# Staging of the gather indices for the embedding-row gathers: engine that does it, point in the program, and the semaphores around it

A Trainium2 kernel in raw Bass, reviewed for correctness before it was run.

## The reference

~~~python
import numpy as np
import jax
import jax.numpy as jnp
def _softmax(x, axis=-1):
    return jax.nn.softmax(x, axis=axis)
def _gelu(x):
    return jax.nn.gelu(x, approximate=True)
def _silu(x):
    return jax.nn.silu(x)
def _sigmoid(x):
    return jax.nn.sigmoid(x)
def _layernorm(x, axis=-1, eps=1e-05):
    m = jnp.mean(x, axis=axis, keepdims=True)
    v = jnp.var(x, axis=axis, keepdims=True)
    return (x - m) / jnp.sqrt(v + eps)
def _scatter_add(tgt, idx, src, axis=0):
    return tgt.at[idx].add(src)
def _segment_sum(src, seg, n):
    return jax.ops.segment_sum(src, seg, n)
kernel_name = 'mk_rec_standalone_d1_rec_r8_fe6721'
def setup_inputs(seed: int=0):
    np.random.seed(seed)
    _w = jnp.asarray
    def _rec_inputs():
        import jax
        import jax.numpy as jnp
        _rk = jax.random.key(seed)
        r_idx = jax.random.randint(jax.random.fold_in(_rk, 1), (512, 16, 20), 0, 12500, jnp.int32)
        return r_idx
    r_idx = _rec_inputs()
    def _L0_rec_setup():
        import jax, jax.numpy as jnp
        import numpy as np
        NUM_TABLES = 16
        VOCAB = 12500
        EMBED_DIM = 64
        MLP_DIMS = [NUM_TABLES * EMBED_DIM, 512, 256, 1]
        key = jax.random.key(seed)
        k_idx, k_emb, *k_mlp = jax.random.split(key, 2 + 2 * (len(MLP_DIMS) - 1))
        idx = jax.random.randint(k_idx, (1024, NUM_TABLES, 20), 0, VOCAB, dtype=jnp.int64 if jax.config.read('jax_enable_x64') else jnp.int32)
        emb = jax.random.normal(k_emb, (NUM_TABLES, VOCAB, EMBED_DIM), dtype=jnp.float32) * 0.01
        Ws, bs = ([], [])
        for i, (d0, d1) in enumerate(zip(MLP_DIMS, MLP_DIMS[1:])):
            Ws.append(jax.random.normal(k_mlp[2 * i], (d0, d1), dtype=jnp.float32) * (1.0 / np.sqrt(d0)))
            bs.append(jax.random.normal(k_mlp[2 * i + 1], (d1,), dtype=jnp.float32) * 0.01)
        return {'idx': idx, 'emb': emb, 'W0': Ws[0], 'b0': bs[0], 'W1': Ws[1], 'b1': bs[1], 'W2': Ws[2], 'b2': bs[2]}
    _L0_rec_all = _L0_rec_setup()
    _L0_rec_in = {k: v for k, v in _L0_rec_all.items() if k in ('emb', 'W0', 'b0', 'W1', 'b1', 'W2', 'b2')}
    del _L0_rec_all
    return {'r_idx': r_idx, 'L0_rec_emb': _L0_rec_in['emb'], 'L0_rec_W0': _L0_rec_in['W0'], 'L0_rec_b0': _L0_rec_in['b0'], 'L0_rec_W1': _L0_rec_in['W1'], 'L0_rec_b1': _L0_rec_in['b1'], 'L0_rec_W2': _L0_rec_in['W2'], 'L0_rec_b2': _L0_rec_in['b2']}
def reference(r_idx, L0_rec_emb, L0_rec_W0, L0_rec_b0, L0_rec_W1, L0_rec_b1, L0_rec_W2, L0_rec_b2):
    import jax
    import jax.numpy as jnp
    def _L0_rec_ref(idx, emb, W0, b0, W1, b1, W2, b2):
        import jax, jax.numpy as jnp
        import numpy as np
        NUM_TABLES = 16
        VOCAB = 12500
        EMBED_DIM = 64
        MLP_DIMS = [NUM_TABLES * EMBED_DIM, 512, 256, 1]
        pooled = jax.vmap(lambda w, i: w[i].mean(axis=1), in_axes=(0, 1), out_axes=1)(emb, idx)
        B = pooled.shape[0]
        cat = pooled.reshape(B, -1)
        h = jax.nn.relu(cat @ W0 + b0)
        h = jax.nn.relu(h @ W1 + b1)
        out = h @ W2 + b2
        return out[:, 0]
    y = _L0_rec_ref(r_idx, L0_rec_emb, L0_rec_W0, L0_rec_b0, L0_rec_W1, L0_rec_b1, L0_rec_W2, L0_rec_b2)
    return y
_drawn_inputs = setup_inputs
def setup_inputs(seed=0):
    import zlib
    import numpy as np
    out = dict(_drawn_inputs(seed))
    spreads = {}
    factors = {}
    for name, (base, spread) in spreads.items():
        noise = np.random.default_rng([zlib.crc32(name.encode()), seed]).standard_normal(out[name].shape)
        drawn = base * np.exp(spread * noise) if base else spread * noise
        out[name] = jnp.asarray(drawn.astype(out[name].dtype))
    for name, factor in factors.items():
        out[name] = (out[name] * factor).astype(out[name].dtype)
    return out
~~~

## The kernel before

This version passed the check below.

~~~python
from contextlib import ExitStack
import concourse.bass as bass
from concourse import mybir
ALU = mybir.AluOpType
ACT = mybir.ActivationFunctionType
F32 = mybir.dt.float32
I32 = mybir.dt.int32
U32 = mybir.dt.uint32
BF16 = mybir.dt.bfloat16
F8E3 = mybir.dt.float8e3
P = 128
F8E3_ONE = 64.0
def embedding_bags_mlp(nc, r_idx, emb, W0, b0, W1, b1, W2, b2, out):
    B, T, J = r_idx.shape
    _, V, D = emb.shape
    H0, H1 = W0.shape[1], W1.shape[1]
    M0, M1 = H0 // P, H1 // P
    BT = B // P
    TD = 10
    TU = TD // 2
    TG = T - TD
    C = TG // 2
    G = C * BT
    JS = J // 2
    SLOT_ROWS = 2 * JS
    CH = -(-V // P)
    CH += CH % 2
    PC = 14
    NP = CH // PC
    F = 3
    Y = -(-B // (4 * F))
    YP = Y + Y % 2
    X = 2 * Y
    BH = F * X
    BS = 5
    STEPS = -(-Y // BS)
    ACT_STEPS = (3, 6)
    DVE_STEPS = STEPS - len(ACT_STEPS)
    SPLIT_AFTER = ((0, 2, 4, 6), (4, 6))
    assert 2 * D == P and B % P == 0 and TG % 2 == 0 and TD % 2 == 0 and NP * PC == CH and PC % 2 == 0
    assert J < 32 and F * J <= 60 and BS * CH <= 512 and BH <= 512 and 2 * BH >= B
    assert (TD - 1) * V + CH * P <= T * V and V * T < 2 ** 24 and G >= TD
    assert STEPS <= 2 * NP
    SHIFT = 17
    MUL = 2 ** SHIFT // CH
    assert MUL * V < 2 ** 24 and all(v // CH - (v * MUL >> SHIFT) in (0, 1) for v in range(V))
    R6 = 2 * F
    MUL6, SHIFT6 = 10923, 16
    assert all(b // R6 == b * MUL6 >> SHIFT6 for b in range(B)) and R6 == 6
    emb_rows = emb.rearrange("t v d -> (t v) d")
    with ExitStack() as ctx:
        def sb(name, shape, dt):
            return ctx.enter_context(nc.sbuf_tensor(name, shape, dt))
        def psum(name):
            return ctx.enter_context(nc.psum_tensor(name, [P, 512], F32))
        def sem(name):
            return ctx.enter_context(nc.semaphore(name))
        counts = [sb(f"counts{hb}", [P, X, CH], I32) for hb in range(2)]
        count_bytes = [c[:].rearrange("p x h -> p (x h)").bitcast(F8E3)
                       .rearrange("p (x h f) -> p x h f", h=CH, f=4) for c in counts]
        values = sb("values", [P, 3, PC * D], F32)
        values_hi = [values[:, k, :].bitcast(BF16).rearrange("p (n w) -> p n w", w=2)[:, :, 1] for k in range(3)]
        rest = sb("rest", [P, 2, PC * D], F32)
        rest_hi = [rest[:, k, :].bitcast(BF16).rearrange("p (n w) -> p n w", w=2)[:, :, 1] for k in range(2)]
        hi_mid = sb("hi_mid", [P, NP, PC, 2, D], BF16)
        lo = sb("lo", [P, NP, PC * D], BF16)
        onehot_q = sb("onehot_q", [P, P, YP], BF16)
        onehot_h = sb("onehot_h", [P, CH, YP], BF16)
        number = sb("number", [P, P, YP], BF16)
        index_q = sb("index_q", [P, TD, 2 * YP], BF16)
        index_h = sb("index_h", [P, TD, 2 * YP], BF16)
        worth = sb("worth", [P, 1], F32)
        part_sum = sb("part_sum", [P, 2, BH], F32)
        dense_sum = sb("dense_sum", [P, TD // 2 * 2 * BH], F32)
        rows = sb("rows", [P, 2, JS, 2 * D], F32)
        slot_sum = sb("slot_sum", [P, 2, 2 * D], F32)
        gathered_sum = sb("gathered_sum", [P, G * P], F32)
        identity = sb("identity", [P, P], F32)
        idx_in = sb("idx_in", [P, BT, T * J], I32)
        idx_rows = sb("idx_rows", [P, G * 2 * SLOT_ROWS], I32)
        idx_now = sb("idx_now", [P, 2, SLOT_ROWS], I32)
        part_no = sb("part_no", [P, 4], I32)
        part_f = sb("part_f", [P, 4], F32)
        bag_no = sb("bag_no", [P, 3, BT], I32)
        bag_f = sb("bag_f", [P, 2, BT], F32)
        residue = sb("residue", [P, BT, R6], F32)
        y_no = sb("y_no", [P, 2 * YP], F32)
        n_no = sb("n_no", [P, P], F32)
        choose_y = sb("choose_y", [P, BT, 2 * YP], BF16)
        w1 = sb("w1", [P, M0, H1], F32)
        w2 = sb("w2", [P, M1], F32)
        bias0 = sb("bias0", [P, M0], F32)
        bias1 = sb("bias1", [P, M1], F32)
        bias2 = sb("bias2", [1, 1], F32)
        y = sb("y", [1, B], F32)
        NI = BT * TD * J
        early = counts[1][:].rearrange("p x h -> p (x h)")
        int_a, int_b, int_c, int_d = (early[:, k * NI:(k + 1) * NI] for k in range(4))
        val_q, val_h = (early[:, (4 + k) * NI:(5 + k) * NI].bitcast(F32)
                        .rearrange("p (n t j) -> p n t j", n=BT, t=TD) for k in range(2))
        NS = BT * TD * P
        spread_words = counts[0][:].rearrange("p x h -> p (x h)")[:, 0:NS]
        spread = [spread_words[:, k * NS // 2:(k + 1) * NS // 2].bitcast(BF16)
                  .rearrange("p (n t c) -> p n t c", n=BT, t=TD) for k in range(2)]
        assert 6 * NI <= X * CH and NS <= X * CH
        late = counts[0][:].rearrange("p x h -> p (x h)").bitcast(F32)
        w0_dense = late[:, 0:TU * H0].rearrange("p (t n) -> p t n", n=H0)
        w0_gathered = late[:, TU * H0:(TU + C) * H0].rearrange("p (c n) -> p c n", n=H0)
        assert (TU + C) * H0 <= X * CH
        hidden = hi_mid[:].rearrange("p k c a d -> p (k c a d)").bitcast(F32)
        h0 = hidden[:, 0:M0 * B].rearrange("p (m b) -> p m b", b=B)
        h1 = hidden[:, M0 * B:(M0 + M1) * B].rearrange("p (m b) -> p m b", b=B)
        assert (M0 + M1) * B <= CH * D
        ps_sum = [psum(f"ps_sum{hb}") for hb in range(2)]
        ps_count = [[psum(f"ps_count{k}_{g}") for g in range(2)] for k in range(2)]
        ps_bag = psum("ps_bag")
        ps_y = psum("ps_y")
        ps_h0 = [ps_count[0][0], ps_count[0][1], ps_count[1][0], ps_count[1][1]]
        assert M0 == 4 and M1 == 2
        idx_landed = sem("idx_landed")
        numbers_made = sem("numbers_made")
        zeroed = sem("zeroed")
        identity_made = sem("identity_made")
        pads_zeroed = sem("pads_zeroed")
        gather_idx_made = sem("gather_idx_made")
        idx_copied = sem("idx_copied")
        group_opened = sem("group_opened")
        landed = [sem(f"landed{s}") for s in range(2)]
        slot_summed = sem("slot_summed")
        bag_summed = sem("bag_summed")
        bag_free = sem("bag_free")
        dve_step = sem("dve_step")
        qh_made = sem("qh_made")
        choice_made = sem("choice_made")
        spread_q_made = sem("spread_q_made")
        spread_h_made = sem("spread_h_made")
        turned = sem("turned")
        index_q_made = sem("index_q_made")
        index_h_made = sem("index_h_made")
        number_made = sem("number_made")
        worth_made = sem("worth_made")
        piece_landed = [sem(f"piece_landed{k}") for k in range(NP)]
        piece_used = sem("piece_used")
        rest_made = sem("rest_made")
        lo_made = sem("lo_made")
        hi_made = sem("hi_made")
        mid_made = sem("mid_made")
        onehot_h_made = sem("onehot_h_made")
        onehot_h_weighed = sem("onehot_h_weighed")
        onehot_q_made = sem("onehot_q_made")
        counted = sem("counted")
        kept = [sem("kept_act"), sem("kept_dve")]
        half_summed = sem("half_summed")
        part_kept = sem("part_kept")
        half_kept = sem("half_kept")
        pe_gate = sem("pe_gate")
        weights_landed = sem("weights_landed")
        w0_landed = sem("w0_landed")
        h0_summed = sem("h0_summed")
        h0_ready = sem("h0_ready")
        h1_summed = sem("h1_summed")
        h1_ready = sem("h1_ready")
        y_summed = sem("y_summed")
        y_ready = sem("y_ready")
        out_landed = sem("out_landed")
        def table_piece(t, k):
            v = emb_rows[bass.ds(t * V, P * CH), :] if not isinstance(t, int) else emb_rows[t * V:t * V + P * CH, :]
            return v.rearrange("(p h) d -> p (h d)", h=CH)[:, k * PC * D:(k + 1) * PC * D]
        block = ctx.enter_context(nc.Block())
        @block.sync
        def _(sp):
            sp.dma_start(idx_in[:], r_idx.rearrange("(n p) t j -> p n (t j)", p=P)).then_inc(idx_landed, 16)
            def load_piece(t, k):
                if k == 0 and not (isinstance(t, int) and t == 0):
                    for taken in (rest_made, hi_made):
                        sp.wait_ge(taken, NP * t)
                elif k >= 3 or not (isinstance(t, int) and t == 0):
                    for taken in (rest_made, hi_made):
                        sp.wait_ge(taken, NP * t + k - 2)
                sp.dma_start(values[:, k % 3, :], table_piece(t, k)).then_inc(piece_landed[k], 16)
            for k in range(3):
                load_piece(0, k)
            sp.dma_start(w1[:], W1.rearrange("(c p) n -> p c n", p=P)).then_inc(weights_landed, 16)
            with nc.allow_non_contiguous_dma(reason="a few hundred values, once"):
                sp.dma_start(bias0[:], b0.rearrange("(c p) -> p c", p=P)).then_inc(weights_landed, 16)
                sp.dma_start(bias1[:], b1.rearrange("(c p) -> p c", p=P)).then_inc(weights_landed, 16)
                sp.dma_start(w2[:], W2.rearrange("(c p) n -> p (c n)", p=P)).then_inc(weights_landed, 16)
            sp.dma_start(bias2[:], b2.rearrange("(a n) -> a n", a=1)).then_inc(weights_landed, 16)
            for k in range(3, NP):
                load_piece(0, k)
            with sp.Fori(1, TD) as t:
                for k in range(NP):
                    load_piece(t, k)
            sp.wait_ge(half_summed, TD)
            for a in range(2):
                sp.dma_start(w0_dense[a * D:(a + 1) * D, :, :],
                             W0[a * TU * D:(a + 1) * TU * D].rearrange("(t p) n -> p t n", p=D)).then_inc(w0_landed, 16)
            sp.dma_start(w0_gathered, W0[TD * D:T * D].rearrange("(c p) n -> p c n", p=P)).then_inc(w0_landed, 16)
            sp.wait_ge(y_ready, 2)
            sp.dma_start(out.rearrange("(a n) -> a n", a=1), y[:]).then_inc(out_landed, 16)
            sp.wait_ge(out_landed, 16)
        @block.gpsimd
        def _(pool):
            nc.gpsimd.iota(bag_no[:, 0, :], [[P, BT]], base=0, channel_multiplier=1).then_inc(numbers_made, 1)
            nc.gpsimd.iota(part_no[:, 0:1], [[0, 1]], base=0, channel_multiplier=1).then_inc(numbers_made, 1)
            nc.gpsimd.iota(y_no[:], [[Y, 2], [1, YP]], base=0, channel_multiplier=0,
                           allow_small_or_imprecise_dtypes=True).then_inc(numbers_made, 1)
            nc.gpsimd.iota(n_no[:], [[1, P]], base=0, channel_multiplier=0,
                           allow_small_or_imprecise_dtypes=True).then_inc(numbers_made, 1)
            for k in range(2):
                for g in range(2):
                    nc.gpsimd.memset(spread[k][:, :, :, 64 * g + F * J:64 * g + 64], 0.0).then_inc(pads_zeroed, 1)
            nc.gpsimd.memset(identity[:], 0.0).then_inc(zeroed, 1)
            pool.wait_ge(zeroed, 1)
            nc.gpsimd.affine_select(out=identity[:], in_=identity[:], compare_op=ALU.not_equal, fill=1.0,
                                    base=0, pattern=[[-1, P]], channel_multiplier=1).then_inc(identity_made, 1)
            pool.wait_ge(gather_idx_made, TG)
            with pool.Fori(0, G) as i:
                for s in range(2):
                    pool.wait_ge(slot_summed, 2 * i + s + 1)
                    nc.gpsimd.tensor_copy(idx_now[:, s, :],
                                          idx_rows[:, bass.ds((2 * i + s) * SLOT_ROWS, SLOT_ROWS)]).then_inc(idx_copied, 1)
                    pool.wait_ge(idx_copied, 2 * i + s + 1)
                    pool.sem_inc(group_opened, 1)
                    for a in range(2):
                        for j in range(JS):
                            nc.gpsimd.indirect_dma_start(
                                rows[:, s, j, a * D:(a + 1) * D], None, emb_rows,
                                bass.IndirectOffsetOnAxis(
                                    ap=idx_now[:, s, a * JS + j:a * JS + j + 1].bitcast(U32), axis=0),
                            ).then_inc(landed[s], 16)
        @block.vector
        def _(dve):
            dve.wait_ge(idx_landed, 16)
            gi = idx_rows[:].rearrange("p (c n s a j) -> p c n s a j", c=C, n=BT, s=2, a=2)
            for t in range(TG):
                nc.vector.tensor_scalar(
                    gi[:, t // 2, :, :, t % 2, :],
                    idx_in[:, :, (TD + t) * J:(TD + t + 1) * J].rearrange("p n (s j) -> p n s j", s=2),
                    float((TD + t) * V), None, ALU.add).then_inc(gather_idx_made, 1)
            dense = idx_in[:, :, 0:TD * J]
            a3, b3, c3, d3 = (x.rearrange("p (n i) -> p n i", n=BT) for x in (int_a, int_b, int_c, int_d))
            nc.vector.tensor_scalar(a3, dense, float(MUL), None, ALU.mult).then_inc(dve_step, 1)
            dve.wait_ge(dve_step, 1)
            nc.vector.tensor_scalar(b3, a3, SHIFT, None, ALU.logical_shift_right).then_inc(dve_step, 1)
            dve.wait_ge(dve_step, 2)
            nc.vector.scalar_tensor_tensor(out=c3, in0=b3, scalar=float(-CH), in1=dense,
                                           op0=ALU.mult, op1=ALU.add).then_inc(dve_step, 1)
            dve.wait_ge(dve_step, 3)
            nc.vector.tensor_scalar(d3, c3, float(CH), None, ALU.is_ge).then_inc(dve_step, 1)
            dve.wait_ge(dve_step, 4)
            flat_q, flat_h = (x.rearrange("p n t j -> p (n t j)") for x in (val_q, val_h))
            nc.vector.scalar_tensor_tensor(out=flat_h, in0=int_d, scalar=float(-CH), in1=int_c,
                                           op0=ALU.mult, op1=ALU.add).then_inc(qh_made, 1)
            nc.vector.tensor_tensor(flat_q, int_b, int_d, ALU.add).then_inc(qh_made, 1)
            dve.wait_ge(numbers_made, 4)
            nc.vector.tensor_scalar(bag_no[:, 1, :], bag_no[:, 0, :], float(MUL6), None, ALU.mult).then_inc(dve_step, 1)
            dve.wait_ge(dve_step, 5)
            nc.vector.tensor_scalar(bag_no[:, 2, :], bag_no[:, 1, :], SHIFT6, None,
                                    ALU.logical_shift_right).then_inc(dve_step, 1)
            dve.wait_ge(dve_step, 6)
            nc.vector.tensor_copy(bag_f[:, 0, :], bag_no[:, 2, :]).then_inc(dve_step, 1)
            nc.vector.scalar_tensor_tensor(out=bag_f[:, 1, :], in0=bag_no[:, 2, :], scalar=float(-R6),
                                           in1=bag_no[:, 0, :], op0=ALU.mult, op1=ALU.add).then_inc(dve_step, 1)
            dve.wait_ge(dve_step, 8)
            for r in range(R6):
                nc.vector.tensor_scalar(residue[:, :, r], bag_f[:, 1, :], float(r), None,
                                        ALU.is_equal).then_inc(choice_made, 1)
            for n in range(BT):
                nc.vector.tensor_scalar(choose_y[:, n, :], y_no[:], bag_f[:, 0, n:n + 1], None,
                                        ALU.is_equal).then_inc(choice_made, 1)
            dve.wait_ge(qh_made, 2)
            dve.wait_ge(choice_made, R6 + BT)
            for n in range(BT):
                for r in range(R6):
                    c = 64 * (r // F) + J * (r % F)
                    nc.vector.tensor_scalar(spread[0][:, n, :, c:c + J], val_q[:, n, :, :], residue[:, n, r:r + 1],
                                            None, ALU.mult).then_inc(spread_q_made, 1)
            nc.vector.tensor_scalar(part_no[:, 1:2], part_no[:, 0:1], 63, None, ALU.bitwise_and).then_inc(dve_step, 1)
            dve.wait_ge(dve_step, 9)
            for f in (1, 2):
                nc.vector.tensor_scalar(part_f[:, f:f + 1], part_no[:, 1:2], float(J * f), float(256 ** f - 256 ** (f - 1)),
                                        ALU.is_ge, ALU.mult).then_inc(dve_step, 1)
            dve.wait_ge(dve_step, 11)
            nc.vector.scalar_tensor_tensor(out=worth[:], in0=part_f[:, 1:2], scalar=1.0, in1=part_f[:, 2:3],
                                           op0=ALU.add, op1=ALU.add).then_inc(worth_made, 1)
            def split(t, k):
                dve.wait_ge(piece_landed[k], 16 * t + 16)
                if k >= 2:
                    dve.wait_ge(mid_made, NP * t + k - 1)
                elif not isinstance(t, int) or t > 0:
                    dve.wait_ge(mid_made, NP * t)
                nc.vector.tensor_tensor(rest[:, k % 2, :], values[:, k % 3, :], values_hi[k % 3],
                                        ALU.subtract).then_inc(rest_made, 1)
                dve.wait_ge(rest_made, NP * t + k + 1)
                dve.wait_ge(piece_used, NP * t + k + 1)
                nc.vector.tensor_tensor(lo[:, k, :], rest[:, k % 2, :], rest_hi[k % 2],
                                        ALU.subtract).then_inc(lo_made, 1)
            def sum_slot(g, s):
                dve.wait_ge(landed[s], 16 * SLOT_ROWS * g + 16 * SLOT_ROWS)
                if not isinstance(g, int) or g > 0:
                    dve.wait_ge(bag_summed, g)
                nc.vector.tensor_reduce(slot_sum[:, s, :], rows[:, s, :, :].rearrange("p j e -> p e j"),
                                        axis=mybir.AxisListType.X, op=ALU.add).then_inc(slot_summed, 1)
            def one_hots(t, hb):
                if not (isinstance(t, int) and t == 0 and hb == 0):
                    dve.wait_ge(counted, (2 * t + hb) * STEPS)
                def of(index, n):
                    v = index[:, bass.ds(t, 1), hb * YP:(hb + 1) * YP] if not isinstance(t, int) \
                        else index[:, t:t + 1, hb * YP:(hb + 1) * YP]
                    return v.to_broadcast([P, n, YP])
                nc.vector.tensor_tensor(onehot_h[:], number[:, 0:CH, :], of(index_h, CH),
                                        ALU.is_equal).then_inc(onehot_h_made, 1)
                nc.vector.tensor_tensor(onehot_q[:], number[:], of(index_q, P),
                                        ALU.is_equal).then_inc(onehot_q_made, 1)
            def keep(t, hb, s):
                if s in ACT_STEPS:
                    return
                n = min(BS, Y - s * BS)
                dve.wait_ge(counted, (2 * t + hb) * STEPS + s + 1)
                nc.vector.tensor_copy(counts[hb][:, 2 * s * BS + 1:2 * (s * BS + n):2, :],
                                      ps_count[s % 2][1][:, 0:n * CH].rearrange("p (y h) -> p y h", h=CH)
                                      ).then_inc(kept[1], 1)
            def keep_sum(t, hb, upper):
                dve.wait_ge(part_kept, 2 * t + hb + 1)
                at = (2 * (t - TU * upper) + hb) * BH
                where = slice(D * upper, D * upper + D)
                dst = dense_sum[where, bass.ds(at, BH)] if not isinstance(t, int) else dense_sum[where, at:at + BH]
                nc.vector.scalar_tensor_tensor(out=dst, in0=ps_sum[hb][0:D, 0:BH], scalar=F8E3_ONE / J,
                                               in1=part_sum[D:P, hb, :], op0=ALU.mult, op1=ALU.add
                                               ).then_inc(half_kept, 1)
            dve.wait_ge(turned, 2)
            for k in range(2):
                nc.vector.tensor_copy(index_q[:, k * TD // 2:(k + 1) * TD // 2, :],
                                      ps_count[0][k][:, 0:TD * YP].rearrange("p (t y) -> p t y", y=2 * YP)
                                      ).then_inc(index_q_made, 1)
            dve.wait_ge(index_q_made, 2)
            dve.wait_ge(index_h_made, 2)
            dve.wait_ge(number_made, 1)
            one_hots(0, 0)
            for k in range(3):
                split(0, k)
            for s in range(STEPS):
                keep(0, 0, s)
            one_hots(0, 1)
            sum_slot(0, 0)
            sum_slot(0, 1)
            def table_steps(t, upper, last):
                for s in range(STEPS):
                    keep(t, 1, s)
                    if s in SPLIT_AFTER[0]:
                        split(t, 3 + SPLIT_AFTER[0].index(s))
                if not last:
                    one_hots(t + 1, 0)
                sum_slot(t + 1, 0)
                keep_sum(t, 0, upper)
                if not last:
                    for s in range(STEPS):
                        keep(t + 1, 0, s)
                        if s in SPLIT_AFTER[1]:
                            split(t + 1, SPLIT_AFTER[1].index(s))
                    one_hots(t + 1, 1)
                    split(t + 1, 2)
                sum_slot(t + 1, 1)
                keep_sum(t, 1, upper)
            with dve.Fori(0, TU) as t:
                table_steps(t, 0, False)
            with dve.Fori(TU, TD - 1) as t:
                table_steps(t, 1, False)
            table_steps(TD - 1, 1, True)
            for g in range(TD + 1, G):
                sum_slot(g, 0)
                sum_slot(g, 1)
        @block.scalar
        def _(act):
            act.sem_inc(slot_summed, 2)
            act.sem_inc(bag_free, 1)
            act.sem_inc(half_kept, 2)
            act.sem_inc(piece_used, NP)
            act.wait_ge(numbers_made, 4)
            nc.scalar.activation(number[:], n_no[:].rearrange("p (n a) -> p n a", a=1).to_broadcast([P, P, YP]),
                                 ACT.Copy).then_inc(number_made, 1)
            act.wait_ge(qh_made, 2)
            act.wait_ge(choice_made, R6 + BT)
            for n in range(BT):
                for r in range(R6):
                    c = 64 * (r // F) + J * (r % F)
                    nc.scalar.activation(spread[1][:, n, :, c:c + J], val_h[:, n, :, :], ACT.Copy,
                                         scale=residue[:, n, r:r + 1]).then_inc(spread_h_made, 1)
            act.wait_ge(turned, 4)
            for k in range(2):
                nc.scalar.activation(index_h[:, k * TD // 2:(k + 1) * TD // 2, :],
                                     ps_count[1][k][:, 0:TD * YP].rearrange("p (t y) -> p t y", y=2 * YP),
                                     ACT.Copy).then_inc(index_h_made, 1)
            def weigh(t, hb):
                act.wait_ge(onehot_h_made, 2 * t + hb + 1)
                nc.scalar.activation(onehot_h[:], onehot_h[:], ACT.Copy, scale=worth[:, 0:1]).then_inc(onehot_h_weighed, 1)
            def split(t, k):
                act.wait_ge(piece_landed[k], 16 * t + 16)
                act.wait_ge(piece_used, NP * t + k + 1)
                nc.scalar.activation(hi_mid[:, k, :, 0, :], values_hi[k % 3].rearrange("p (c d) -> p c d", d=D),
                                     ACT.Copy).then_inc(hi_made, 1)
                act.wait_ge(rest_made, NP * t + k + 1)
                nc.scalar.activation(hi_mid[:, k, :, 1, :], rest_hi[k % 2].rearrange("p (c d) -> p c d", d=D),
                                     ACT.Copy).then_inc(mid_made, 1)
            def keep(t, hb, s):
                n = min(BS, Y - s * BS)
                act.wait_ge(counted, (2 * t + hb) * STEPS + s + 1)
                for g in range(2 if s in ACT_STEPS else 1):
                    last = nc.scalar.activation(counts[hb][:, 2 * s * BS + g:2 * (s * BS + n) - 1 + g:2, :],
                                                ps_count[s % 2][g][:, 0:n * CH].rearrange("p (y h) -> p y h", h=CH),
                                                ACT.Copy)
                last.then_inc(kept[0], 1)
            def keep_sum(t, hb):
                if hb == 0:
                    act.wait_ge(half_summed, t + 1)
                else:
                    act.wait_ge(piece_used, NP * t + 2 * NP)
                act.wait_ge(half_kept, 2 * t + hb + 1)
                nc.scalar.activation(part_sum[D:P, hb, :], ps_sum[hb][D:P, 0:BH], ACT.Copy,
                                     scale=F8E3_ONE / J).then_inc(part_kept, 1)
            def keep_bag(g):
                act.wait_ge(bag_summed, g + 1)
                dst = gathered_sum[:, bass.ds(g * P, P)] if not isinstance(g, int) else gathered_sum[:, g * P:(g + 1) * P]
                nc.scalar.activation(dst, ps_bag[:, 0:P], ACT.Copy, scale=1.0 / J).then_inc(bag_free, 1)
            act.wait_ge(worth_made, 1)
            weigh(0, 0)
            for k in range(3):
                split(0, k)
            for s in range(STEPS):
                keep(0, 0, s)
            weigh(0, 1)
            def table_steps(t, last):
                for s in range(STEPS):
                    keep(t, 1, s)
                    if s in SPLIT_AFTER[0]:
                        split(t, 3 + SPLIT_AFTER[0].index(s))
                if not last:
                    weigh(t + 1, 0)
                keep_bag(t)
                keep_sum(t, 0)
                if not last:
                    for s in range(STEPS):
                        keep(t + 1, 0, s)
                        if s in SPLIT_AFTER[1]:
                            split(t + 1, SPLIT_AFTER[1].index(s))
                    weigh(t + 1, 1)
                    split(t + 1, 2)
                keep_sum(t, 1)
            with act.Fori(0, TD - 1) as t:
                table_steps(t, False)
            table_steps(TD - 1, True)
            def layers(n, b0_, b1_):
                for m in range(M0):
                    act.wait_ge(h0_summed, n * M0 + m + 1)
                    nc.scalar.activation(h0[:, m, b0_:b1_], ps_h0[m][:, b0_:b1_], ACT.Relu,
                                         bias=bias0[:, m:m + 1]).then_inc(h0_ready, 1)
                for m in range(M1):
                    act.wait_ge(h1_summed, n * M1 + m + 1)
                    nc.scalar.activation(h1[:, m, b0_:b1_], ps_sum[m][:, b0_:b1_], ACT.Relu,
                                         bias=bias1[:, m:m + 1]).then_inc(h1_ready, 1)
                act.wait_ge(y_summed, n + 1)
                nc.scalar.activation(y[:, b0_:b1_], ps_y[0:1, b0_:b1_], ACT.Identity, bias=bias2[:]).then_inc(y_ready, 1)
            act.wait_ge(weights_landed, 16 * 5)
            for g in range(TD, G - 1):
                keep_bag(g)
            layers(0, 0, B - P)
            keep_bag(G - 1)
            layers(1, B - P, B)
        @block.tensor
        def _(pe):
            for kind, made in ((0, spread_q_made), (1, spread_h_made)):
                pe.wait_ge(pads_zeroed, 4)
                pe.wait_ge(choice_made, R6 + BT)
                pe.wait_ge(made, BT * R6)
                for t in range(TD):
                    bank = ps_count[kind][t // (TD // 2)]
                    at = t % (TD // 2) * 2 * YP
                    for n in range(BT):
                        last = nc.tensor.matmul(bank[:, at:at + 2 * YP], spread[kind][:, n, t, :], choose_y[:, n, :],
                                                start=(n == 0), stop=(n == BT - 1))
                    if t % (TD // 2) == TD // 2 - 1:
                        last.then_inc(turned, 1)
            def count(t, hb, s):
                n = min(BS, Y - s * BS)
                if s == 0:
                    pe.wait_ge(onehot_h_weighed, 2 * t + hb + 1)
                    pe.wait_ge(onehot_q_made, 2 * t + hb + 1)
                if s >= 2:
                    pe.wait_ge(kept[0], (2 * t + hb) * STEPS + s - 1)
                    pe.wait_ge(kept[1], (2 * t + hb) * DVE_STEPS + s - 1 - sum(x <= s - 2 for x in ACT_STEPS))
                for yy in range(n):
                    for g in range(2):
                        last = nc.tensor.matmul(ps_count[s % 2][g][:, yy * CH:(yy + 1) * CH],
                                                onehot_q[64 * g:64 * g + F * J, :, s * BS + yy],
                                                onehot_h[64 * g:64 * g + F * J, :, s * BS + yy],
                                                start=True, stop=True)
                last.then_inc(counted, 1)
            def turn_bags(g):
                pe.wait_ge(slot_summed, 2 * g + 4)
                pe.wait_ge(bag_free, g + 1)
                for s in range(2):
                    last = nc.tensor.matmul(ps_bag[:, 0:P], slot_sum[:, s, :], identity[:],
                                            start=(s == 0), stop=(s == 1))
                last.then_inc(bag_summed, 1)
            def half(t, hb, following):
                for k, steps in zip(kept, (STEPS, DVE_STEPS)):
                    pe.wait_ge(k, (2 * t + hb + 1) * steps)
                    pe.sem_inc(pe_gate, 1)
                pe.wait_ge(half_kept, 2 * t + hb + 1)
                pe.sem_inc(pe_gate, 1)
                for k in range(NP):
                    if following is not None and 2 * k < STEPS:
                        count(*following, 2 * k)
                    if hb == 0:
                        for made in (mid_made, lo_made):
                            pe.wait_ge(made, NP * t + k + 1)
                            pe.sem_inc(pe_gate, 1)
                    for c in range(PC):
                        nc.tensor.matmul(ps_sum[hb][:, 0:BH], hi_mid[:, k, c, :, :].rearrange("p a d -> p (a d)"),
                                         count_bytes[hb][:, :, k * PC + c, 0:F],
                                         start=(k == 0 and c == 0), stop=False)
                    if following is not None and 2 * k + 1 < STEPS:
                        count(*following, 2 * k + 1)
                    if hb == 0 and k == NP - 2:
                        turn_bags(t)
                    for c in range(PC):
                        odd = c % 2
                        last = nc.tensor.matmul(ps_sum[hb][odd * D:(odd + 1) * D, 0:BH], lo[:, k, c * D:(c + 1) * D],
                                                count_bytes[hb][:, :, k * PC + c, 0:F],
                                                start=False, stop=(k == NP - 1 and c >= PC - 2))
                    if hb == 1:
                        last.then_inc(piece_used, 1)
                    elif k == NP - 1:
                        last.then_inc(half_summed, 1)
            pe.wait_ge(index_q_made, 2)
            pe.wait_ge(index_h_made, 2)
            pe.wait_ge(identity_made, 1)
            for s in range(STEPS):
                count(0, 0, s)
            with pe.Fori(0, TD - 1) as t:
                half(t, 0, (t, 1))
                half(t, 1, (t + 1, 0))
            half(TD - 1, 0, (TD - 1, 1))
            half(TD - 1, 1, None)
            pe.wait_ge(w0_landed, 16 * 3)
            pe.wait_ge(half_kept, 2 * TD + 2)
            for m in range(M0):
                for t in range(TU):
                    nc.tensor.matmul(ps_h0[m][:, 0:B], w0_dense[:, t, m * P:(m + 1) * P],
                                     dense_sum[:, t * 2 * BH:t * 2 * BH + B], start=(t == 0), stop=False)
            def add_group(g):
                c, n = g // BT, g % BT
                pe.wait_ge(bag_free, g + 2)
                for m in range(M0):
                    last = nc.tensor.matmul(ps_h0[m][:, n * P:(n + 1) * P], w0_gathered[:, c, m * P:(m + 1) * P],
                                            gathered_sum[:, g * P:(g + 1) * P], start=False, stop=(g >= G - 2),
                                            skip_group_check=(g == G - 1))
                    if g >= G - 2:
                        last.then_inc(h0_summed, 1)
            def layers(n, b0_, b1_):
                for m in range(M1):
                    for c in range(M0):
                        pe.wait_ge(h0_ready, n * M0 + c + 1)
                        last = nc.tensor.matmul(ps_sum[m][:, b0_:b1_], w1[:, c, m * P:(m + 1) * P],
                                                h0[:, c, b0_:b1_], start=(c == 0), stop=(c == M0 - 1))
                    last.then_inc(h1_summed, 1)
                for c in range(M1):
                    pe.wait_ge(h1_ready, n * M1 + c + 1)
                    last = nc.tensor.matmul(ps_y[0:1, b0_:b1_], w2[:, c:c + 1], h1[:, c, b0_:b1_],
                                            start=(c == 0), stop=(c == M1 - 1))
                last.then_inc(y_summed, 1)
            for g in range(TD):
                add_group(g)
            for g in range(TD, G - 1):
                turn_bags(g)
                add_group(g)
            pe.wait_ge(weights_landed, 16 * 5)
            layers(0, 0, B - P)
            turn_bags(G - 1)
            add_group(G - 1)
            layers(1, B - P, B)
_INS = ["r_idx", "L0_rec_emb", "L0_rec_W0", "L0_rec_b0", "L0_rec_W1", "L0_rec_b1", "L0_rec_W2", "L0_rec_b2"]
def kernel(**inputs):
    import numpy as _np
    import concourse.bacc as _bacc
    from concourse import mybir as _mybir
    from concourse.bass_utils import run_bass_kernel_spmd as _run
    nc = _bacc.Bacc("TRN2", target_bir_lowering=False, num_devices=1)
    arrays, args = {}, []
    for name in _INS:
        a = _np.ascontiguousarray(inputs[name])
        arrays[f"in_{name}"] = a
        args.append(nc.dram_tensor(f"in_{name}", a.shape, _mybir.dt.from_np(a.dtype), kind="ExternalInput").ap())
    n = inputs["r_idx"].shape[0]
    args.append(nc.dram_tensor("out_y", (n,), _mybir.dt.float32, kind="ExternalOutput").ap())
    embedding_bags_mlp(nc, *args)
    r = _run(nc, [arrays], core_ids=[0])
    return r.results[0]["out_y"]
~~~

## The change

Each gather slot needs its 20 row indices at a fixed address, `idx_now[:, s, :]`, before GpSimd can issue that slot's indirect DMAs. The copy from `idx_rows` moves from GpSimd to VectorE, which makes it as soon as the slot's previous gathers have landed and before it sums their rows. The first two slots are staged once tables `TD` and `TD + 1` have been offset, so the first gathers need not wait for all six. GpSimd then only waits on semaphores and issues DMAs.

~~~diff
--- before.py
+++ after.py
@@ -213,14 +213,11 @@
             nc.gpsimd.memset(identity[:], 0.0).then_inc(zeroed, 1)
             pool.wait_ge(zeroed, 1)
             nc.gpsimd.affine_select(out=identity[:], in_=identity[:], compare_op=ALU.not_equal, fill=1.0,
                                     base=0, pattern=[[-1, P]], channel_multiplier=1).then_inc(identity_made, 1)
-            pool.wait_ge(gather_idx_made, TG)
             with pool.Fori(0, G) as i:
                 for s in range(2):
                     pool.wait_ge(slot_summed, 2 * i + s + 1)
-                    nc.gpsimd.tensor_copy(idx_now[:, s, :],
-                                          idx_rows[:, bass.ds((2 * i + s) * SLOT_ROWS, SLOT_ROWS)]).then_inc(idx_copied, 1)
                     pool.wait_ge(idx_copied, 2 * i + s + 1)
                     pool.sem_inc(group_opened, 1)
                     for a in range(2):
                         for j in range(JS):
@@ -230,15 +227,23 @@
                                     ap=idx_now[:, s, a * JS + j:a * JS + j + 1].bitcast(U32), axis=0),
                             ).then_inc(landed[s], 16)
         @block.vector
         def _(dve):
+            def next_indices(g, s):
+                at = (2 * g + s) * SLOT_ROWS
+                src = idx_rows[:, bass.ds(at, SLOT_ROWS)] if not isinstance(g, int) else idx_rows[:, at:at + SLOT_ROWS]
+                nc.vector.tensor_copy(idx_now[:, s, :], src).then_inc(idx_copied, 1)
             dve.wait_ge(idx_landed, 16)
             gi = idx_rows[:].rearrange("p (c n s a j) -> p c n s a j", c=C, n=BT, s=2, a=2)
             for t in range(TG):
                 nc.vector.tensor_scalar(
                     gi[:, t // 2, :, :, t % 2, :],
                     idx_in[:, :, (TD + t) * J:(TD + t + 1) * J].rearrange("p n (s j) -> p n s j", s=2),
                     float((TD + t) * V), None, ALU.add).then_inc(gather_idx_made, 1)
+                if t == 1:
+                    dve.wait_ge(gather_idx_made, 2)
+                    for s in range(2):
+                        next_indices(0, s)
             dense = idx_in[:, :, 0:TD * J]
             a3, b3, c3, d3 = (x.rearrange("p (n i) -> p n i", n=BT) for x in (int_a, int_b, int_c, int_d))
             nc.vector.tensor_scalar(a3, dense, float(MUL), None, ALU.mult).then_inc(dve_step, 1)
             dve.wait_ge(dve_step, 1)
@@ -297,8 +302,10 @@
                 nc.vector.tensor_tensor(lo[:, k, :], rest[:, k % 2, :], rest_hi[k % 2],
                                         ALU.subtract).then_inc(lo_made, 1)
             def sum_slot(g, s):
                 dve.wait_ge(landed[s], 16 * SLOT_ROWS * g + 16 * SLOT_ROWS)
+                if not isinstance(g, int) or g < G - 1:
+                    next_indices(g + 1, s)
                 if not isinstance(g, int) or g > 0:
                     dve.wait_ge(bag_summed, g)
                 nc.vector.tensor_reduce(slot_sum[:, s, :], rows[:, s, :, :].rearrange("p j e -> p e j"),
                                         axis=mybir.AxisListType.X, op=ALU.add).then_inc(slot_summed, 1)
@@ -336,8 +343,9 @@
                                       ).then_inc(index_q_made, 1)
             dve.wait_ge(index_q_made, 2)
             dve.wait_ge(index_h_made, 2)
             dve.wait_ge(number_made, 1)
+            dve.wait_ge(gather_idx_made, TG)
             one_hots(0, 0)
             for k in range(3):
                 split(0, k)
             for s in range(STEPS):
~~~

## The check

The check is the build for the chip, then a run in the instruction-level simulator with its race detector on. The run must end, and the outputs must be finite and agree with the reference within bounds. The ways it can end:

A. it passes
B. a data race: two accesses to the same memory (SBUF, PSUM or DRAM) that nothing orders, a PSUM bank conflict among them
C. a semaphore race: a wait that different increments can meet, or an increment or clear that is not ordered with a wait and can change what the wait sees
D. deadlock or hang: instructions wait on each other for ever, whether the build finds the cycle, the simulator stops, or the run times out
E. NaN or inf turns up in an output or on the way
F. wrong values: finite, but they differ from the reference by more than the check allows
G. a read of memory that was never written or still holds another tile's data, or an access out of bounds
H. the build refuses the kernel: no space, an operand or instruction that the hardware rules do not allow, or a check of the builder such as low-precision accumulation
I. the chip stops the program with an error

## The review, before the run

Sizes: G = 12, BT = 4, TG = 6, JS = 10, SLOT_ROWS = 20, so `idx_rows` is 480 wide and `idx_now` is [P, 2, 20].

**`idx_now`, overwrite while gathers still use it.** This is the place that deserves the least trust, because writer and reader are now on different engines. VectorE writes slot s for group g+1 inside `sum_slot(g, s)`, after `dve.wait_ge(landed[s], 16 * SLOT_ROWS * g + 16 * SLOT_ROWS)`. Each (group, slot) issues 2·10 DMAs of 16, which is 320, so the threshold 320(g+1) needs every DMA of groups 0..g on that slot. GpSimd cannot add group g+1's increments early, because it first needs `slot_summed` and `idx_copied` from this same `sum_slot`. The full count therefore means that every reader of the old indices is done. The other slot occupies other bytes.

**`idx_now`, read after write.** GpSimd waits `idx_copied` ≥ 2i+s+1 before `pool.sem_inc(group_opened, 1)` and the DMAs. VectorE increments in the order (0,0), (0,1), (1,0), (1,1), up to (11,1), which is 24 in total. Count 2i+s+1 is exactly copy (i, s). One engine makes all the increments, in order; `counted` on TensorE already relies on the same pattern.

**Trips.** `sum_slot` runs for g = 0, then 1..5 and 6..9 in the two loops, then 10 and 11. `g < G - 1` drops the copy only at g = 11. The dynamic calls stage at most group 10, offset (20+1)·20 = 420, ending at 440. The static call at g = 10 stages group 11, ending at 480, the exact width.

**`idx_rows`, same-engine read after write.** Program order alone is not enough here; the Trainium skill's page "VectorE: DVE Perf Modes" reports stale reads between consecutive Vector instructions without a semaphore. Group 0 lies in c = 0, n = 0, columns 0..39, which t = 0 and t = 1 fill completely. `dve.wait_ge(gather_idx_made, 2)` covers both, and no third increment has been issued by then. Later tables write from column 160 on, away from those reads. Every later copy follows `dve.wait_ge(gather_idx_made, TG)`, placed before `one_hots(0, 0)` and so before `sum_slot(0, 0)`. Removing the GpSimd wait on that semaphore loses nothing, since GpSimd no longer reads `idx_rows`.

**`rows` and `slot_sum`.** The reduce still follows the `landed` wait in VectorE's in-order stream; the copy merely sits between them. Refilling `rows[:, s]` still needs `slot_summed` ≥ 2i+s+1, with the initial 2 from ScalarE. `slot_sum` is still protected by `bag_summed`.

**Deadlock.** The first copies need only `idx_landed` and the first two table offsets, so gathers (0,0) and (0,1) start. For i ≥ 1, copy (i, s) comes before the reduce of (i−1, s), whose `slot_summed` GpSimd already waits for. The new wait adds no edge that was not implied. The copy also precedes the `bag_summed` wait of its own `sum_slot` call.

**Build rules.** Register-held offsets on VectorE operands already occur in `one_hots` and `keep_sum`, and `(2 * g + s) * SLOT_ROWS` has the form of `keep_sum`'s `at`. Back-to-back waits with loop-dependent values already occur in `load_piece` and `count`. Two more address expressions per loop body add slight register pressure. Both operands are [P, 20] int32 in SBUF.

**Numerics.** The same skill page says that VectorE computes in fp32, exact for integers below 2^24. Row numbers stay below 16·12500 = 200000, so the copy is exact. The `bitcast(U32)` is unchanged.

**Uninitialised reads.** Both halves a = 0 and a = 1 of group 0 are written before the first copy, and all of `idx_rows` before the second pair.

**Port contention.** A VectorE copy in a 2-port mode can delay GpSimd's descriptor generation. That costs time only.

Chances: A 94%, B 2%, C 1%, D 1%, E 0%, F 0.5%, G 0.5%, H 1%, I 0%.

Forecast: A.

## The result

The version passed the check.

## Which parts matter

Each of these was run through the same check:

- the change without its part at lines 217 to 217 (from `pool.wait_ge(gather_idx_made, TG)`) of the kernel before: passed the check
- the change without its part at lines 221 to 222 (from `nc.gpsimd.tensor_copy(idx_now[:, s, :],`) of the kernel before: read memory that it had not written, or went out of bounds ("RuntimeError: Attempt to read data for sbuf tensor idx_rows (id: 25) accessed memory that's uninitialized")

## Why

The change holds because every hand-over through `idx_now`, now from VectorE to GpSimd and back, and through `idx_rows`, now within VectorE, has a completed semaphore count between its two ends.

**Overwriting indices that gathers still use.** In `sum_slot(g, s)`, VectorE stages group g+1 only after `dve.wait_ge(landed[s], 16 * SLOT_ROWS * g + 16 * SLOT_ROWS)`. One group on one slot is 20 DMAs of 16, so 320. GpSimd cannot add the next group's increments early, since it waits for `slot_summed` and `idx_copied` from that same `sum_slot`. The threshold 320(g+1) is therefore met only when every gather that used the old indices is complete. Had `next_indices(g + 1, s)` stood before that wait, nothing would have ordered the write against gathers still reading `idx_now` (not run).

**Gathers reading the new indices.** `pool.wait_ge(idx_copied, 2 * i + s + 1)` stays in front of the DMAs. VectorE makes all 24 increments in the order (0,0), (0,1), (1,0) and so on, so the count names the copy exactly. For i = 0 this wait is the only guard, because `act.sem_inc(slot_summed, 2)` already lets GpSimd through both `slot_summed` waits.

**Reading `idx_rows`.** The first two copies read columns 0..39, which tables t = 0 and t = 1 fill. `dve.wait_ge(gather_idx_made, 2)` stands right after those two writes and before the third, so the count cannot come from any other table. Tables t = 2 to 5 write from column 160 on. Groups 4 and above need those columns, and `dve.wait_ge(gather_idx_made, TG)` precedes the first `sum_slot`. Without the first wait the first two copies would lean on VectorE's program order alone, and without the second the later copies would have no wait on the last four offsets themselves (not run).

**What the partial runs decide.** With the GpSimd copy left in beside the new VectorE copies and the GpSimd wait on `gather_idx_made` gone, the run stopped with "RuntimeError: Attempt to read data for sbuf tensor idx_rows (id: 25) accessed memory that's uninitialized". The code explains it. The preset `slot_summed` lets GpSimd reach its copy as soon as its own setup is done, and nothing then makes it wait until VectorE has filled `idx_rows`. So that wait may go only because the copy goes with it. Leaving the wait in and making the rest of the change also passed, so its removal is not needed for correctness. It only lets the first gathers start before all six tables are offset.

**Bounds.** Dynamic calls stage at most group 10, columns 400..439. The static calls at g = 10 stage group 11, columns 440..479, the last of the 480. The test `g < G - 1` stops a copy for group 12, which would start at column 480 (not run without it).

**No cycle.** In `sum_slot`, the `landed` wait comes first, then the copy, then the `bag_summed` wait, then the reduce. GpSimd already waits for the reduce of (i−1, s). The copy it also needs stands before that reduce, so for i ≥ 1 it gains no new dependency. The first two copies wait on nothing from GpSimd.

**Not settled.** No run removes either new VectorE wait, or moves the copy ahead of the `landed` wait. No timing is shown, so whether the gathers start earlier in practice is open.

## On a chip

By the code, the copied row numbers are small enough to be exact and the new hand-overs wait on completed instructions and DMAs, but the simulator pass shows nothing about speed. The Trainium skill's page "SBUF — State Buffer" says that a VectorE copy in a 2-port mode locks GpSimd out of the shared SBUF ports, so that GpSimd cannot write descriptors meanwhile; an int32 [P, 20] copy may run in that mode, which would cost time and not correctness.

## The review in hindsight

The forecast was right. A main step it rests on, which no run tests by itself, is the count on `landed[s]`: 320 per group and slot, with the next group's increments held back by this same `sum_slot`. That makes the full count proof that the old indices are no longer in use.

The step "Removing the GpSimd wait on that semaphore loses nothing, since GpSimd no longer reads `idx_rows`" agrees with the runs. The full change passes without the wait, keeping the wait passes too, and keeping the copy without the wait reads unwritten `idx_rows`. The review did mention the initial 2 on `slot_summed`, but only for `rows`. It did not draw out that the preset makes `idx_copied` the sole guard on the first two slots.

Columns 0..39 against 160 and up were worked out with numbers and agree with the layout `"p (c n s a j) -> p c n s a j"`. No real flaw stands out.

## What to carry to other kernels

When a copy moves from one engine to another, list what the old engine waited for on that copy's behalf, and check that each wait moves with it or has lost its reader. A wait must not go while a read that rests on it stays; here, dropping the wait while the read stayed hit unwritten memory. Look for semaphores that are preset, because on the first trip a wait on one may hold nothing back. For a staging buffer refilled by another engine, show that the completion count cannot be reached by increments of a later group.
